# A change to a kernel

A Trainium2 kernel in raw Bass. Each change is traced through the code before it is run; then its result is given, and at the end why.

## The inputs

From the reference program:

~~~python
kernel_name = 'mk_adj_preln_d4_adj_r2_cc2d4e'
~~~

The reference program's inputs, by name, type and shape:

~~~text
x: float32 [8, 1024, 128]
adj: float32 [8, 1024, 1024]
L0_gnn_eps: float32 [1]
L0_gnn_W1: float32 [128, 256]
L0_gnn_b1: float32 [256]
L0_gnn_W2: float32 [256, 128]
L0_gnn_b2: float32 [128]
L1_gnn_W: float32 [128, 128]
L1_gnn_b: float32 [128]
L2_gnn_W_q: float32 [128, 128]
L2_gnn_W_k: float32 [128, 128]
L2_gnn_W_v: float32 [128, 128]
L2_gnn_W_e: float32 [8, 1]
L2_gnn_W_o: float32 [128, 128]
L3_gnn_W: float32 [4, 128, 128]
L3_gnn_w1: float32 [4, 128]
L3_gnn_b1: float32 [4]
L3_gnn_w2: float32 [4, 128]
L3_gnn_b2: float32 [4]
L3_gnn_alpha: float32 [4]
L3_gnn_bias: float32 [4, 128]
~~~

## The kernel

This version passes the check below. Parts that the changes do not touch are left out, as marked.

~~~python
from contextlib import ExitStack
import numpy as np
import concourse.bass as bass
from concourse import mybir
F32 = mybir.dt.float32
BF16 = mybir.dt.bfloat16
I32 = mybir.dt.int32
ALU = mybir.AluOpType
ACT = mybir.ActivationFunctionType
AX = mybir.AxisListType
P = 128
MASKED = -1.0e30
PENALTY = 1.0e9
LN_EPS = 1e-5
TINY = 1e-20
LEAK = 0.2
def graph_layers(nc, x_in, adj, eps0, W1, b1, W2, b2, Wg, bg, Wq, Wk, Wv, We, Wo,
                 W3, w31, b31, w32, b32, alpha, bias3, out, scratch, shifts):
    NB, N, D = x_in.shape
    T = N // P
    C1 = W1.shape[1] // P
    H = We.shape[0]
    HD = D // H
    H3 = W3.shape[0]
    HALF = 512
    NH = N // HALF
    PARTS = 3
    KS = 6 * HD
    RING = 8
    SCALE = float(HD) ** -0.5
    assert D == P and C1 * P == W1.shape[1] and NH == 2 and (T * H + T + T * H3) % RING == 0 and H == 8 and T == 8
    HT = T // 2
    TILES = T * H + T + T * H3
    uses, count = {}, [0] * 4
    def use(unit, *key):
        uses[key] = (unit, count[unit])
        count[unit] += 1
# ... lines 38 to 51 left out
    DIRECT = 2
    MAX_ORDER = [0, 2, 3, 4, 1, 5, 6, 7]
    for h in range(H):
        for i, t in enumerate(MAX_ORDER):
            use((h * T + i + 2) % 4, "max", h, t)
        if h == 5:
            use(2, "maxT", 0)
    use(3, "maxT", 1)
    FOLDS = 6
# ... lines 61 to 90 left out
    for t in range(T):
        use(2 + t % 2, "tail", t)
    with ExitStack() as ctx:
        def sb(name, shape, dt=F32):
            return ctx.enter_context(nc.sbuf_tensor(name, shape, dt))
        def sem(name):
            return ctx.enter_context(nc.semaphore(name))
        U = [ctx.enter_context(nc.psum_tensor(f"U{i}", [P, N], F32)) for i in range(4)]
        ident = sb("ident", [P, P])
        identB = sb("identB", [P, P], BF16)
        identE = sb("identE", [P, P])
        w1 = sb("w1", [P, C1 * P])
        w2 = sb("w2", [P, C1, P])
        b1c = sb("b1c", [P, C1])
        b2r = sb("b2r", [P, P])
        bgr = sb("bgr", [P, P])
        wT = sb("wT", [P, 5, P])
        w3 = sb("w3", [P, H3, P])
        b3r = sb("b3r", [P, H3, P])
        u12 = sb("u12", [P, 2, H3])
        col = sb("col", [P, 64])
        epsc, wec, b31c, b32c, alc = col[:, 0:1], col[:, 1:1 + H], col[:, 10:10 + H3], col[:, 14:14 + H3], col[:, 18:18 + H3]
        oneE, one, wabs, wpos, oma, mhalf = col[:, 22:23], col[:, 23:24], col[:, 24:24 + H], col[:, 32:32 + H], col[:, 40:40 + H3], col[:, 48:48 + T]
        wneg = col[:, 56:56 + H]
        signf = sb("signf", [P, H])
        signi = sb("signi", [P, H], I32)
        adjN = sb("adjN", [P, T, N])
        adjB = adjN[:, :, :].rearrange("p t n -> p (t n)").bitcast(BF16).rearrange("p (t n) -> p t n", t=T)
        mask0 = sb("mask0", [P, N], BF16)
        maskN = [mask0[:, :]] + [adjB[:, t - 1, 0:N] for t in range(1, T)]
        adjT = sb("adjT", [P, T, N])
        pm = sb("pm", [P, 2 * 2 * N])
        hb = pm[:, :].rearrange("p (t c) -> p t c", t=T)
        m0 = sb("m0", [P, N])
        stacks = sb("stacks", [P, 2 * H * N], BF16)
        qs = stacks[:, 0:H * N].rearrange("p (h n) -> p h n", h=H)
        ks = stacks[:, H * N:].rearrange("p (h n) -> p h n", h=H)
        s32 = stacks[:, :].bitcast(F32)
        vals = s32[:, 0:T * H3 * P].rearrange("p (t h d) -> p t h d", t=T, h=H3)
        numT = s32[:, T * H3 * P:].rearrange("p (h n) -> p h n", h=H3)
        ring = sb("ring", [P, RING, N])
        hid = ring[:, 0:C1, :]
        flat = ring[:, :, :].rearrange("p k n -> p (k n)")
        folds = flat.bitcast(BF16).rearrange("p (s k n) -> p s k n", s=2, k=RING)
        wnat = flat[:, 0:5 * P].rearrange("p (k d) -> p k d", k=5)
        w3v = flat[:, N:2 * N].rearrange("p (k h d) -> p k h d", k=2, h=H3)
        utmp = flat[:, 2 * N:2 * N + H3 * P].rearrange("p (h d) -> p h d", h=H3)
        misc = sb("misc", [P, 3 * N])
        parts = misc[:, :].bitcast(BF16).rearrange("p (s k n) -> p s k n", s=2, k=PARTS)
        rho = misc[:, 0:2 * N].rearrange("p (h n) -> p h n", h=2)
        tail = misc[:, :].rearrange("p (k c) -> p k c", c=HALF)
        va = sb("va", [P, T, H, 32])
        denS = va[:, :, :, :].rearrange("p t h c -> p (t h c)").rearrange("p (h n) -> p h n", h=H3)
        xin = sb("xin", [P, T, P])
# ... lines 145 to 148 left out
        caT = sb("caT", [P, N])
        drep = m0[:, :].rearrange("p (t h c) -> p t h c", t=T, h=H3)
        st = sb("st", [P, T, 6])
        mv = sb("mv", [P, T, 2])
# ... lines 153 to 174 left out
        plain_sum = sem("plain_sum")
        mask_ready = sem("mask_ready")
        x_loaded = sem("x_loaded")
        x_taken = sem("x_taken")
        x_based = sem("x_based")
        x_stored = sem("x_stored")
        x_final = sem("x_final")
        full = [sem(f"full{i}") for i in range(4)]
        free = [sem(f"free{i}") for i in range(4)]
        own_stats = sem("own_stats")
        own_main = sem("own_main")
        own_tail = sem("own_tail")
        elu_part = sem("elu_part")
        passed = sem("passed")
        relu_neg = sem("relu_neg")
        mneg_ready = sem("mneg_ready")
        ln_var = sem("ln_var")
        ln_rstd = sem("ln_rstd")
        ln_coef = sem("ln_coef")
        h_ready = sem("h_ready")
        deg_ok = sem("deg_ok")
        parts_own = sem("parts_own")
        parts_ready = sem("parts_ready")
        parts_out = sem("parts_out")
        stacked0 = [sem(f"stacked0_{h}") for h in range(H)]
        stacked = sem("stacked")
        folded = sem("folded")
        shift_out = sem("shift_out")
        shift_in = [sem(f"shift_in{c}") for c in range(2)]
        ones_row = sem("ones_row")
        m0_ready = sem("m0_ready")
        pm_ready = sem("pm_ready")
        pm_used = sem("pm_used")
        mixed = sem("mixed")
        drep_ready = sem("drep_ready")
        weights = sem("weights")
        tile_used = sem("tile_used")
        f2_part = sem("f2_part")
        f2_max = sem("f2_max")
        f2_mid = sem("f2_mid")
        tjdj = sem("tjdj")
        amrep_ready = sem("amrep_ready")
        d_ready = sem("d_ready")
        k_ready = sem("k_ready")
        hb_ready = sem("hb_ready")
        elu_ready = sem("elu_ready")
        elu_sum = sem("elu_sum")
        N_W = 20
        OWN_STATS, OWN_MAIN, OWN_TAIL = 4 + T + 4, 37, 2 * T
        block = ctx.enter_context(nc.Block())
        def wait_full(eng, b, *key):
            u, n = uses[key]
            eng.wait_ge(full[u], b * count[u] + n + 1)
            return U[u]
        def wait_free(b, *key):
            u, n = uses[key]
            nc.tensor.wait_ge(free[u], b * count[u] + n + 1)
            return U[u]
        def wait_read(eng, b, *key):
            u, n = uses[key]
            eng.wait_ge(free[u], b * count[u] + n + 2)
        def wait_fold(eng, b, h, step):
            eng.wait_ge(folded, b * FOLDS * H + fold_order.index((h, step)) + 1)
        def apart(eng):
            eng.sem_inc(passed, 1)
        def freed(ins, *key):
            return ins.then_inc(free[uses[key][0]], 1)
        def filled(ins, *key):
            return ins.then_inc(full[uses[key][0]], 1)
# ... lines 244 to 246 left out
        def row(ap):
            return ap.partition_broadcast(P)
        def graphs(eng, prologue, main, between, epilogue):
            prologue()
            with eng.Fori(0, NB - 1) as b:
                main(b, True)
                between(b)
            main(NB - 1, False)
            epilogue(NB - 1)
        BETWEEN = [("agg", 0), ("tail", 0), ("agg", 1), ("agg", 2), ("tail", 1), ("agg", 3), ("tail", 2), ("agg", 4), ("agg", 5),
# ... lines 257 to 259 left out
        def _(sp):
            n = 0
            def load(dst, src):
                nonlocal n
                n += 1
                sp.dma_start(dst, src).then_inc(w_in, 16)
            def load_adj(b):
                for t in range(T):
                    sp.dma_start(adjN[:, t, :], adj_v[bass.ds(b, 1), t].rearrange("a p m -> (a p) m")).then_inc(adj_in[t], 16)
            def load_x(b):
                sp.dma_start(xin[:, :, :], x_v[bass.ds(b, 1)].rearrange("a p t d -> (a p) t d")).then_inc(x_loaded, 16)
            load_x(0)
            load_adj(0)
            load(w1[:, :], W1)
            load(w2[:, :, :], W2.rearrange("(c p) n -> p c n", p=P))
            for c in range(C1):
                load(b1c[:, c:c + 1], b1[c * P:(c + 1) * P].unsqueeze(1))
            load(b2r[:, :], row(b2))
            load(bgr[:, :], row(bg))
            for i, w in enumerate((Wg, Wq, Wk, Wv, Wo)):
                load(wnat[:, i, :], w)
            load(w3[:, :, :], W3.rearrange("h f o -> f h o"))
            load(b3r[:, :, :].rearrange("p h o -> p (h o)"), row(bias3.rearrange("h o -> (h o)")))
            load(w3v[:, 0, :, :].rearrange("p h o -> p (h o)"), row(w31.rearrange("h o -> (h o)")))
            load(w3v[:, 1, :, :].rearrange("p h o -> p (h o)"), row(w32.rearrange("h o -> (h o)")))
            load(epsc, row(eps0))
            load(wec, row(We.rearrange("h o -> (h o)")))
            load(b31c, row(b31))
            load(b32c, row(b32))
            load(alc, row(alpha))
            assert n == N_W
            def main(b, more):
                wait_read(sp, b, "q")
                apart(sp)
                wait_read(sp, b, "k")
                for h in range(H):
                    for s, dst in enumerate((qs, ks)):
                        sp.dma_start(dst[0:HD, h, :], parts[h * HD:(h + 1) * HD, s, 0, :]).then_inc(stacked0[h], 16)
                for s in range(2):
                    sp.wait_ge(parts_ready, b * 2 + s + 1)
                    sp.dma_start(scratch[s].rearrange("k r n -> r k n"), parts[:, s, :, :]).then_inc(parts_out, 16)
                sp.wait_ge(parts_out, b * 32 + 32)
                for s, dst in ((0, qs), (1, ks)):
                    src = scratch[s].rearrange("k (h d) n -> k d h n", h=H)
                    order = (0, 0, 0, 1, 1, 2) if s == 0 else (0, 1, 2, 0, 1, 0)
                    for i, k in enumerate(order):
                        if i:
                            sp.dma_start(dst[i * HD:(i + 1) * HD, :, :], src[k]).then_inc(stacked, 16)
                for c in range(2):
                    wait_read(sp, b, "maxT", c)
                    sp.dma_start(shifts[c * 4 * N:(c + 1) * 4 * N].rearrange("(k p) -> k p", p=P), mrow[:, c, :]).then_inc(shift_out, 16)
                    sp.wait_ge(shift_out, b * 32 + 16 * c + 16)
                    sp.dma_start(qs[KS:KS + 1, 4 * c:4 * c + 4, :].rearrange("a h n -> a (h n)"),
                                 shifts[c * 4 * N:(c + 1) * 4 * N].unsqueeze(0)).then_inc(shift_in[c], 16)
                if more:
                    for t in MAX_ORDER[-4:]:
                        wait_read(sp, b, "max", H - 1, t)
                        apart(sp)
                    load_adj(b + 1)
                    sp.wait_ge(x_taken, b + 1)
                    apart(sp)
                    load_x(b + 1)
            def store(b):
                sp.wait_ge(x_final, b * T + T)
                apart(sp)
                sp.dma_start(out_v[bass.ds(b, 1)].rearrange("a p t d -> (a p) t d"), hb[:, :, 0:P]).then_inc(x_stored, 16)
            graphs(sp, lambda: None, main, store, store)
            sp.wait_ge(x_stored, NB * 16)
        @block.gpsimd
        def _(pool):
            nc.gpsimd.memset(ident[:, :], 0.0).then_inc(setup_pool, 1)
            nc.gpsimd.memset(one, 1.0).then_inc(setup_pool, 1)
            nc.gpsimd.memset(mhalf, -0.5).then_inc(setup_pool, 1)
            pool.wait_ge(setup_pool, 3)
            nc.gpsimd.affine_select(out=ident[:, :], in_=ident[:, :], compare_op=ALU.not_equal, fill=1.0,
                                    base=0, pattern=[[-1, P]], channel_multiplier=1).then_inc(setup_pool, 1)
            pool.wait_ge(setup_pool, 4)
            pool.wait_ge(w_in, 16 * N_W)
            def norm(b, k):
                for half in range(2):
                    c = slice(half * HT, half * HT + HT)
                    pool.wait_ge(ln_var, b * 8 + 2 * k + half + 1)
                    nc.gpsimd.tensor_tensor(rstd[:, c], ve[:, c], mhalf[:, c], ALU.pow).then_inc(ln_rstd, 1)
            def stats(b):
                norm(b, 0)
                pool.wait_ge(deg_ok, b * 2 + 1)
                nc.gpsimd.tensor_tensor(dpos, degc, mhalf, ALU.pow).then_inc(deg_ok, 1)
                pool.wait_ge(h_ready, b * 4 * T + T)
                nc.gpsimd.tensor_tensor(xin[:, :, :], xin[:, :, :], b2r[:, :].unsqueeze(1).to_broadcast([P, T, P]), ALU.add).then_inc(x_based, 1)
            def main(b, more):
                norm(b, 1)
                norm(b, 2)
                for s, (name, src) in enumerate((("q", tmpT), ("k", m0))):
                    wait_read(pool, b, name)
                    nc.gpsimd.tensor_tensor(src[:, :], src[:, :], parts[:, s, 0, :], ALU.subtract).then_inc(parts_own, 1)
                    pool.wait_ge(parts_own, b * 4 + 2 * s + 1)
                    apart(pool)
                    nc.gpsimd.tensor_copy(parts[:, s, 1, :], src[:, :]).then_inc(parts_own, 1)
                    pool.wait_ge(parts_own, b * 4 + 2 * s + 2)
                    nc.gpsimd.tensor_tensor(parts[:, s, 2, :], src[:, :], parts[:, s, 1, :], ALU.subtract).then_inc(parts_ready, 1)
                pool.wait_ge(parts_ready, b * 2 + 2)
                apart(pool)
                nc.gpsimd.memset(ks[KS:KS + 1, :, :], 1.0).then_inc(ones_row, 1)
                pool.wait_ge(ones_row, b + 1)
                for j in range(T):
                    if j:
                        pool.wait_ge(pm_ready, b * T + j)
                    else:
                        pool.wait_ge(parts_ready, b * 2 + 2)
                    apart(pool)
                    nc.gpsimd.tensor_scalar(m0[:, :], adjT[:, j, :], 0.0, MASKED, ALU.is_equal, ALU.mult).then_inc(m0_ready, 1)
                    pool.wait_ge(m0_ready, b * T + j + 1)
                    if j >= 2:
                        pool.wait_ge(pm_used, b * T + j - 1)
                    s = (j % 2) * 2 * N
                    nc.gpsimd.tensor_tensor(pm[:, s:s + N], m0[:, :], adjT[:, j, :], ALU.add)
                    nc.gpsimd.tensor_tensor(pm[:, s + N:s + 2 * N], m0[:, :], adjT[:, j, :], ALU.subtract).then_inc(pm_ready, 1)
                norm(b, 3)
                pool.wait_ge(f2_part, b + 1)
                apart(pool)
                nc.gpsimd.partition_all_reduce(f2x, f2p, P, bass.bass_isa.ReduceOp.max).then_inc(f2_max, 1)
                pool.wait_ge(h_ready, b * 4 * T + 4 * T)
                pool.wait_ge(pm_used, b * T + T)
                for t in range(T):
                    nc.gpsimd.tensor_tensor(hb[:, t, :].rearrange("p (h d) -> p h d", h=H3), b3r[:, :, :],
                                            hN[:, t, :].unsqueeze(1).to_broadcast([P, H3, P]), ALU.add).then_inc(hb_ready, 1)
                if more:
                    stats(b + 1)
            def elu_sums(b, t):
                o = 3 * (t % 2)
                pool.wait_ge(elu_ready, b * T + t + 1)
                nc.gpsimd.tensor_tensor(tail[:, o, :], tail[:, o + 1, :], tail[:, o + 2, :], ALU.add).then_inc(elu_part, 1)
                pool.wait_ge(elu_part, b * 2 * T + 2 * t + 1)
                nc.gpsimd.tensor_tensor(tail[:, o, 0:2 * P], tail[:, o, 0:2 * P], tail[:, o, 2 * P:4 * P], ALU.add).then_inc(elu_part, 1)
                pool.wait_ge(elu_part, b * 2 * T + 2 * t + 2)
                nc.gpsimd.tensor_tensor(tail[:, o, 0:P], tail[:, o, 0:P], tail[:, o, P:2 * P], ALU.add).then_inc(elu_sum, 1)
            def between(b):
                for t in range(T):
                    elu_sums(b, t)
                pool.wait_ge(x_stored, b * 16 + 16)
            graphs(pool, lambda: stats(0), main, between, lambda b: [elu_sums(b, t) for t in range(T)])
        @block.scalar
        def _(act):
            act.wait_ge(w_in, 16 * N_W)
            act.wait_ge(setup_pe, 1)
            nc.scalar.activation(wT[:, :, :].rearrange("p k o -> p (k o)"), U[0][:, 0:5 * P], ACT.Copy).then_inc(setup_pe, 1)
            def normalise(b, k, src):
                for t in range(T):
                    if t % HT == 0:
                        act.wait_ge(ln_coef, b * 8 + 2 * k + t // HT + 1)
                    nc.scalar.activation(hN[:, t, :], src[:, t, :], ACT.Relu, bias=nm[:, t:t + 1],
                                         scale=rstd[:, t:t + 1]).then_inc(h_ready, 1)
            def sums(b, t):
                act.wait_ge(adj_max, b * T + t + 1)
                nc.scalar.activation(tmpT[:, :], adjN[:, t, :], ACT.Copy, accum_out=asum[:, t:t + 1]).then_inc(plain_sum, 1)
                act.wait_ge(plain_sum, b * T + t + 1)
                nc.scalar.activation(tmpT[:, :], adjN[:, t, :], ACT.Exp, bias=namax[:, t:t + 1],
                                     accum_out=esum[:, t:t + 1]).then_inc(adj_sum, 1)
                act.wait_ge(adj_sum, b * T + t + 1)
            def adj_turned(b, m, before=None):
                if before is not None:
                    act.wait_ge(mixed, before * T * H3 + (H3 - 1) * T + m + 1)
                to_sbuf(b, adjT[:, m, :], "adjT", m)
            def to_sbuf(b, dst, *key):
                u = wait_full(act, b, *key)
                freed(nc.scalar.activation(dst, u[:, :], ACT.Copy), *key)
            def hidden(b):
                for c in range(C1):
                    u = wait_full(act, b, "hid", c)
                    freed(nc.scalar.activation(hid[:, c, :], u[:, :], ACT.Relu, bias=b1c[:, c:c + 1]), "hid", c)
            def exp_rho(b, h):
                u = wait_full(act, b, "f1", h)
                if h >= 2:
                    act.wait_ge(mixed, b * T * H3 + (h - 1) * T)
                freed(nc.scalar.activation(rho[:, h % 2, :], u[:, :], ACT.Exp, bias=cb[:, h:h + 1],
                                           scale=-(1.0 - LEAK)), "f1", h)
            def shift_row(b, c):
                u = wait_full(act, b, "maxT", c)
                freed(nc.scalar.activation(mrow[:, c, :], u[0:4 * T, 0:P], ACT.Copy), "maxT", c)
# ... lines 439 to 500 left out
            def elus(b, t):
                o = 3 * (t % 2)
                wait_read(act, b, "tail", t)
                if t >= 2:
                    act.wait_ge(elu_sum, b * T + t - 1)
                nc.scalar.activation(tail[:, o + 1, :], tail[:, o, :], ACT.Relu, scale=-1.0).then_inc(relu_neg, 1)
                act.wait_ge(relu_neg, b * T + t + 1)
                nc.scalar.activation(tail[:, o + 1, :], tail[:, o + 1, :], ACT.Exp, scale=-1.0)
                nc.scalar.activation(tail[:, o + 2, :], tail[:, o, :], ACT.Relu).then_inc(elu_ready, 1)
            def between(b):
                for what, t in BETWEEN:
                    if what == "tail":
                        elus(b, t)
                    elif what == "agg out":
                        to_sbuf(b + 1, tmpT[:, :], "agg", 0)
                    elif what == "hid":
                        hidden(b + 1)
            def prologue():
                for t in range(T):
                    sums(0, t)
                normalise(0, 0, xin)
                for t in range(T):
                    adj_turned(0, t)
                to_sbuf(0, tmpT[:, :], "agg", 0)
                hidden(0)
            graphs(act, prologue, main, between, lambda b: [elus(b, t) for t in range(T)])
        @block.tensor
        def _(pe):
# ... lines 529 to 537 left out
            w3_all = w3[:, :, :].rearrange("p h o -> p (h o)")
            def half(ap, i):
                return ap[:, i * HALF:(i + 1) * HALF]
            def halves(u, lhsT, rhs):
                for i in range(NH):
                    last = pe.matmul(half(u, i), lhsT, half(rhs, i), start=True, stop=True)
                return last
            def aggregate(b, i, m, diag):
                u = wait_free(b, "agg", i) if m == 0 else U[uses["agg", i][0]]
                pe.wait_ge(h_ready, b * 4 * T + i * T + m + 1)
                for k in range(NH):
                    pe.matmul(half(u, k), hN[:, m, :], half(adjT[:, m, :], k), start=(m == 0), stop=False, skip_group_check=True)
                last = pe.matmul(u[:, m * P:(m + 1) * P], hN[:, m, :], diag, start=False, stop=(m == T - 1), skip_group_check=True)
                if m == T - 1:
                    filled(last, "agg", i)
            def node_rows(b, lhs, weights_T, *key):
                for k in range(2):
                    u = wait_free(b, *key, k)
                    for t in range(HT):
                        n = k * HT + t
                        last = pe.matmul(u[:, t * P:(t + 1) * P], lhs[:, n * P:(n + 1) * P], weights_T, start=True, stop=True)
                    filled(last, *key, k)
            def features_up(b, k, *key):
                u = wait_free(b, *key)
                for t in range(T):
                    pe.wait_ge(h_ready, b * 4 * T + k * T + t + 1)
                    last = pe.transpose(u[:, t * P:(t + 1) * P], hN[:, t, :], ident[:, :])
                filled(last, *key)
            def made(b, *key):
                wait_read(pe, b, *key)
            def turn_adj(b, m):
                u = wait_free(b, "adjT", m)
                for t in range(T):
                    if m == 0:
                        pe.wait_ge(adj_in[t], b * 16 + 16)
                    last = pe.transpose(u[:, t * P:(t + 1) * P], adjN[:, t, m * P:(m + 1) * P], ident[:, :])
                filled(last, "adjT", m)
            def aggregate_0(b, m):
                aggregate(b, 0, m, identE[:, :])
            def hidden(b):
                made(b, "agg", 0)
                for c in range(C1):
                    u = wait_free(b, "hid", c)
                    filled(halves(u, w1[:, c * P:(c + 1) * P], tmpT), "hid", c)
            def mlp_out(b):
                for c in range(C1):
                    made(b, "hid", c)
                for k in range(2):
                    u = wait_free(b, "mlp", k)
                    for t in range(HT):
                        n = k * HT + t
                        for c in range(C1):
                            last = pe.matmul(u[:, t * P:(t + 1) * P], hid[:, c, n * P:(n + 1) * P], w2[:, c, :], start=(c == 0), stop=(c == C1 - 1))
                    filled(last, "mlp", k)
            def attend(b, j, g, k):
                pv = U[uses["pv", g][0]]
                if k == 0:
                    pe.wait_ge(weights, b * (T * H + T) + j * H + 4 * g + 4)
                for h4 in range(4):
                    h = 4 * g + h4
                    last = pe.matmul(pv[32 * h4:32 * h4 + 32, k * HALF:(k + 1) * HALF], va[:, j, h, :],
                                     half(ring[:, (j * H + h) % RING, :], k),
                                     start=(j == 0), stop=(j == T - 1), tile_position=(0, 32 * h4), skip_group_check=True)
                if k == 1:
                    last.then_inc(tile_used, 4)
            def sum_columns(b, h, j):
                d = wait_free(b, "den", h) if j == 1 else U[uses["den", h][0]]
                n = T * H + T + h * T + j
                for par in range(2):
                    for k in range(NH):
                        c = 32 * (par * NH + k)
                        last = pe.matmul(d[c:c + 32, 0:HALF], drep[:, j - 1 + par, h, :], half(ring[:, (n - 1 + par) % RING, :], k),
                                         start=(j == 1), stop=(j == T - 1), tile_position=(0, c), skip_group_check=True)
                last.then_inc(tile_used, 2)
            def turn_sums(b, h):
                u = wait_free(b, "denT", h)
                made(b, "den", h)
                for c in range(HALF // P):
                    last = pe.matmul(u[:, c * 4:c * 4 + 4], denS[:, h, c * P:(c + 1) * P], ident[:, 0:P:32], start=True, stop=True)
                filled(last, "denT", h)
            def f1_rows(b, h):
                u = wait_free(b, "f1", h)
                filled(halves(u, u12[:, 0, h:h + 1].to_broadcast([P, P]), hT), "f1", h)
            def main(b, more):
                for m in range(T):
                    aggregate(b, 1, m, ident[:, :])
                made(b, "agg", 1)
                node_rows(b, tmpT, wT[:, 0, :], "lin1")
                features_up(b, 2, "hT", 2)
                made(b, "hT", 2)
                u = wait_free(b, "q")
                filled(halves(u, wT[:, 1, :], hT), "q")
                u = wait_free(b, "k")
                filled(halves(u, wT[:, 2, :], hT), "k")
                u = wait_free(b, "v")
                for t in range(T):
                    last = pe.matmul(u[:, t * P:(t + 1) * P], hT[:, t * P:(t + 1) * P], wT[:, 3, :], start=True, stop=True)
                filled(last, "v")
                for h in range(H):
                    pe.wait_ge(stacked0[h], b * 32 + 32)
                    for t in MAX_ORDER:
                        u = wait_free(b, "max", h, t)
                        for i in range(NH):
                            last = pe.matmul(half(u, i), qs[0:HD, h, t * P:(t + 1) * P], half(ks[0:HD, h, :], i), start=True, stop=t < DIRECT)
                        if t >= DIRECT:
                            if h == 0:
                                pe.wait_ge(mask_ready, b * T + t + 1)
                            for i in range(NH):
                                last = pe.matmul(half(u, i), identB[:, :], half(maskN[t], i), start=False, stop=True)
                        filled(last, "max", h, t)
                    if h == 5:
                        turn_shifts(b, 0)
                turn_shifts(b, 1)
                pe.wait_ge(stacked, b * 160 + 160)
                pe.wait_ge(ones_row, b + 1)
                made(b, "v")
                for g in range(2):
                    wait_free(b, "pv", g)
                for j in range(T):
                    for g in range(2):
                        if j == 0:
                            pe.wait_ge(shift_in[g], b * 16 + 16)
                        before = (j, 0) if g else (j - 1, 1)
                        for h4 in range(4):
                            h = 4 * g + h4
                            u = wait_free(b, "score", j, h)
                            filled(halves(u, ks[0:KS + 1, h, j * P:(j + 1) * P], qs[0:KS + 1, h, :]), "score", j, h)
                            if before[0] >= 0 and h4 >= 2:
                                attend(b, *before, h4 - 2)
                attend(b, T - 1, 1, 0)
                attend(b, T - 1, 1, 1)
                pe.wait_ge(tile_used, b * TILES + T * H)
                pe.sem_inc(full[uses["pv", 0][0]], 1)
                pe.sem_inc(full[uses["pv", 1][0]], 1)
                for g, src in ((0, tmpT), (1, hT)):
                    u = wait_free(b, "oN", g)
                    made(b, "pv", g)
                    for t in range(T):
                        last = pe.transpose(u[:, t * P:(t + 1) * P], src[:, t * P:(t + 1) * P], ident[:, :])
                    filled(last, "oN", g)
                u = wait_free(b, "oT")
                made(b, "oN", 0)
                made(b, "oN", 1)
                for t in range(T):
                    last = pe.transpose(u[:, t * P:(t + 1) * P], hN[:, t, :], ident[:, :])
                filled(last, "oT")
                made(b, "oT")
                node_rows(b, hT, wT[:, 4, :], "wo")
                features_up(b, 3, "hT", 3)
                made(b, "hT", 3)
                u = wait_free(b, "f2")
                for t in range(T):
                    last = pe.matmul(u[:, t * H3:(t + 1) * H3], hT[:, t * P:(t + 1) * P], u12[:, 1, :], start=True, stop=True)
                filled(last, "f2")
                u = wait_free(b, "amax")
                pe.wait_ge(amrep_ready, b + 1)
                for t in range(T):
                    last = pe.transpose(u[:, t * P:(t + 1) * P], m0[:, t * P:(t + 1) * P], ident[:, :])
                filled(last, "amax")
                f1_rows(b, 0)
                f1_rows(b, 1)
                def softmax_adj(j):
                    u = wait_free(b, "ca") if j == 0 else U[uses[("ca",)][0]]
                    n = T * H + j
                    pe.wait_ge(weights, b * (T * H + T) + n + 1)
                    for k in range(NH):
                        last = pe.matmul(half(u, k), hN[:, j, :], half(ring[:, n % RING, :], k), start=(j == 0), stop=(j == T - 1),
                                         skip_group_check=True)
                    last.then_inc(tile_used, 1)
                for t in range(T):
                    u = wait_free(b, "fts", t)
                    filled(pe.matmul(u[:, 0:H3 * P], hT[:, t * P:(t + 1) * P], w3_all, start=True, stop=True), "fts", t)
                    if t:
                        softmax_adj(t - 1)
# ... lines 712 to 714 left out
                pe.wait_ge(drep_ready, b + 1)
                made(b, "fts", T - 2)
                made(b, "fts", T - 1)
                for h in range(H3):
                    u = wait_free(b, "num", h)
                    for j in range(T):
                        pe.wait_ge(mixed, b * T * H3 + h * T + j + 1)
                        for k in range(NH):
                            last = pe.matmul(half(u, k), vals[:, j, h, :], half(ring[:, (T * H + T + h * T + j) % RING, :], k),
                                             start=(j == 0), stop=(j == T - 1), skip_group_check=True)
                        if j == T - 1:
                            filled(last, "num", h)
# ... lines 727 to 739 left out
            def turn_shifts(b, c):
                u = wait_free(b, "maxT", c)
                pe.wait_ge(mneg_ready, b * 2 + c + 1)
                apart(pe)
                filled(pe.transpose(u[0:4 * T, 0:P], mneg[:, 4 * c:4 * c + 4, :].rearrange("p h t -> p (h t)"), ident[:, :]), "maxT", c)
            def finish_rows(b, t):
                u = wait_free(b, "tail", t)
                if t == 0:
                    made(b, "ca")
                    for h in range(H3):
                        made(b, "num", h)
                for h in range(H3):
                    pe.transpose(u[:, h * P:(h + 1) * P], numT[:, h, t * P:(t + 1) * P], ident[:, :])
                filled(pe.matmul(u[:, HALF:2 * HALF], caT[:, t * P:(t + 1) * P], w3_all, start=True, stop=True), "tail", t)
            def between(b):
                for what, t in BETWEEN:
                    if what == "tail":
                        finish_rows(b, t)
                    elif what == "agg":
                        aggregate_0(b + 1, t)
                    elif what == "hid":
                        hidden(b + 1)
                    elif what == "mlp":
                        mlp_out(b + 1)
            def prologue():
                for t in range(T):
                    turn_adj(0, t)
                for m in range(T):
                    aggregate_0(0, m)
                hidden(0)
                mlp_out(0)
            graphs(pe, prologue, main, between, lambda b: [finish_rows(b, t) for t in range(T)])
        @block.vector
        def _(dve):
            V = nc.vector
            k = [0]
            def setup(ins):
                k[0] += 1
                ins.then_inc(own_main, 1)
                dve.wait_ge(own_main, k[0])
            dve.wait_ge(w_in, 16 * N_W)
            dve.wait_ge(setup_pool, 4)
            setup(V.tensor_scalar(oneE, epsc, 1.0, None, ALU.add))
            setup(V.tensor_copy(identB[:, :], ident[:, :]))
            setup(V.tensor_scalar(identE[:, :], ident[:, :], oneE, None, ALU.mult))
            setup(V.tensor_scalar(wneg, wec, -1.0, None, ALU.mult))
            setup(V.tensor_tensor(wabs, wec, wneg, ALU.max))
            setup(V.tensor_scalar(wabs, wabs, TINY, None, ALU.max))
            setup(V.tensor_scalar(wpos, wec, 0.0, None, ALU.max))
            setup(V.tensor_scalar(signf[:, :], wec, 0.0, float(N), ALU.is_lt, ALU.mult))
            setup(V.tensor_copy(signi[:, :], signf[:, :]))
            setup(V.tensor_scalar(oma, alc, -1.0, 1.0, ALU.mult, ALU.add))
            for i in range(2):
                setup(V.tensor_tensor(utmp[:, :, :], w3[:, :, :], w3v[:, i, :, :], ALU.mult))
                setup(V.tensor_reduce(u12[:, i, :], utmp[:, :, :], AX.X, ALU.add))
            dve.sem_inc(setup_dve, 3)
            SET = k[0]
            sign = [dve.value_load(signi[0:1, h:h + 1], min_val=0, max_val=N) for h in range(H)]
            chains = {"stats": (own_stats, OWN_STATS, 0),
                      "main": (own_main, OWN_MAIN, SET), "tail": (own_tail, OWN_TAIL, 0)}
            steps = {}
            def begin(b, phase):
                steps[phase] = [b, 0]
            def own(phase, ins):
                s, per_graph, base = chains[phase]
                steps[phase][1] += 1
                b, c = steps[phase]
                ins.then_inc(s, 1)
                s_at = b * per_graph + base + c
                dve.wait_ge(s, s_at)
            def end(phase):
                assert steps[phase][1] == chains[phase][1], (phase, steps[phase][1])
            def own_freed(b, ins, *key):
                freed(ins, *key)
                wait_read(dve, b, *key)
            def layer_norm(b, i, src, phase, ready=None, with_degree=False):
                for k in range(2):
                    if ready:
                        ready(k)
                    for t in range(k * HT, k * HT + HT):
                        last = V.bn_stats(st[:, t, :], src[:, t, :])
                    own(phase, last)
                    apart(dve)
                    for t in range(k * HT, k * HT + HT):
                        last = V.bn_aggr(mv[:, t, :], st[:, t, :])
                    own(phase, last)
                    c = slice(k * HT, k * HT + HT)
                    V.tensor_scalar(ve[:, c], mv[:, c, 1], LN_EPS, None, ALU.add).then_inc(ln_var, 1)
                for k in range(2):
                    c = slice(k * HT, k * HT + HT)
                    dve.wait_ge(ln_rstd, b * 8 + 2 * i + k + 1)
                    if with_degree:
                        own(phase, V.tensor_tensor(rstd[:, c], rstd[:, c], dinv[:, c], ALU.mult))
                    V.scalar_tensor_tensor(nm[:, c], mv[:, c, 0], -1.0, rstd[:, c], ALU.mult, ALU.mult).then_inc(ln_coef, 1)
            def half_nodes(u):
                return u[:, 0:HALF].rearrange("p (t d) -> p t d", t=HT)
            def adj_max_tile(b, t):
                dve.wait_ge(adj_in[t], b * 16 + 16)
                own("stats", V.tensor_reduce(amax[:, t:t + 1], adjN[:, t, :], AX.X, ALU.max))
                V.tensor_scalar(namax[:, t:t + 1], amax[:, t:t + 1], -1.0, None, ALU.mult).then_inc(adj_max, 1)
            def first_norm(b):
                dve.wait_ge(x_loaded, b * 16 + 16)
                layer_norm(b, 0, xin, "stats")
            def degrees(b):
                dve.wait_ge(adj_sum, b * T + T)
                own("stats", V.tensor_scalar(deg, asum, 1.0, None, ALU.add))
                V.tensor_scalar(degc, deg, 1e-30, None, ALU.max).then_inc(deg_ok, 1)
                dve.wait_ge(deg_ok, b * 2 + 2)
                own("stats", V.tensor_scalar(deg, deg, 0.0, None, ALU.is_gt))
                own("stats", V.tensor_tensor(dinv, deg, dpos, ALU.mult))
                own("stats", V.reciprocal(re, esum))
                end("stats")
            def masks(b):
                wait_full(dve, b, "adjT", T - 1)
                for t in range(T):
                    if t:
                        dve.wait_ge(mask_ready, b * T + t)
                    V.tensor_scalar(maskN[t], adjN[:, t, :], 0.0, MASKED, ALU.is_equal, ALU.mult).then_inc(mask_ready, 1)
            def layer_0(b):
                dve.wait_ge(x_based, b + 1)
                for k in range(2):
                    u = wait_full(dve, b, "mlp", k)
                    c = slice(k * HT, (k + 1) * HT)
                    freed(V.tensor_tensor(x[:, c, :], xin[:, c, :], half_nodes(u), ALU.add), "mlp", k)
            def main(b, more):
                begin(b, "main")
                layer_norm(b, 1, x, "main", ready=lambda k: wait_read(dve, b, "mlp", k), with_degree=True)
                dve.sem_inc(x_taken, 1)
                for k in range(2):
                    c = slice(k * HT, (k + 1) * HT)
                    u = wait_full(dve, b, "lin1", k)
                    ins = V.tensor_tensor(hN[:, c, :], half_nodes(u), dinv[:, c].unsqueeze(2).to_broadcast([P, HT, P]), ALU.mult)
                    own_freed(b, ins, "lin1", k)
                    own("main", V.tensor_tensor(hN[:, c, :], hN[:, c, :], bgr[:, :].unsqueeze(1).to_broadcast([P, HT, P]), ALU.add))
                    own("main", V.scalar_tensor_tensor(x[:, c, :], hN[:, c, :], 0.0, x[:, c, :], ALU.max, ALU.add))
                layer_norm(b, 2, x, "main")
                u = wait_full(dve, b, "k")
                V.tensor_copy(parts[:, 1, 0, :], u[:, :])
                freed(V.tensor_copy(m0[:, :], u[:, :]), "k")
                def fold(h, step):
                    width = HALF >> max(step - 1, 0)
                    if step < 2:
                        wait_read(dve, b, "max", h, DIRECT + 3 * step + 2)
                        f = folds[:, h % 2, 3 * step:3 * step + 3, :]
                    else:
                        wait_fold(dve, b, h, step - 1)
                        f = folds[:, h % 2, 0:T - DIRECT, :]
                    if step == FOLDS - 1:
                        ins = V.tensor_reduce(mx[:, h, DIRECT:T], f[:, :, 0:2 * width], AX.X, ALU.max)
                    else:
                        ins = V.tensor_tensor(f[:, :, 0:width], f[:, :, 0:width], f[:, :, width:2 * width], ALU.max)
                    ins.then_inc(folded, 1)
                def direct_max(h, t):
                    u = wait_full(dve, b, "max", h, t)
                    apart(dve)
                    freed(V.tensor_tensor_reduce(u[:, :], u[:, :], maskN[t], 1.0, 3.0 * MASKED, ALU.add, ALU.max,
                                                 mx[:, h, t:t + 1]), "max", h, t)
                def shifts_of(c):
                    wait_fold(dve, b, 4 * c + 3, FOLDS - 1)
                    wait_read(dve, b, "max", 4 * c + 3, DIRECT - 1)
                    g = slice(4 * c, 4 * c + 4)
                    own("main", V.tensor_tensor(mneg[:, g, :], wpos[:, g].unsqueeze(2).to_broadcast([P, 4, T]),
                                                amax.unsqueeze(1).to_broadcast([P, 4, T]), ALU.mult))
                    own("main", V.tensor_tensor(mneg[:, g, :], mneg[:, g, :], mx[:, g, :], ALU.add))
                    V.tensor_scalar(mneg[:, g, :], mneg[:, g, :], -1.0, None, ALU.mult).then_inc(mneg_ready, 1)
                for h in range(H):
                    direct_max(h, 0)
# ... lines 907 to 921 left out
                for j in range(T):
                    dve.wait_ge(pm_ready, b * T + j + 1)
                    for h in range(H):
# ... lines 925 to 928 left out
                        ins = V.scalar_tensor_tensor(ring[:, n % RING, :], pm[:, bass.ds(sign[h] + (j % 2) * 2 * N, N)],
                                                     wabs[:, h:h + 1], u[:, :], ALU.mult, ALU.add)
                        freed(ins, "score", j, h)
                    wait_read(dve, b, "score", j, H - 2)
                    wait_read(dve, b, "score", j, H - 1)
                    dve.sem_inc(pm_used, 1)
                dve.wait_ge(pm_ready, b * T + T)
                V.tensor_copy(m0[:, :].rearrange("p (t d) -> p t d", t=T), amax.unsqueeze(2).to_broadcast([P, T, P])).then_inc(amrep_ready, 1)
                own("main", V.tensor_tensor(r2[:, :, :], oma.unsqueeze(2).to_broadcast([P, H3, T]), re.unsqueeze(1).to_broadcast([P, H3, T]), ALU.mult))
                for g in range(2):
                    u = wait_full(dve, b, "oN", g)
                    o4 = u[:, :].rearrange("p (t h d) -> p t h d", t=T, h=4)
                    own("main", V.reciprocal(rden[:, :, :], o4[:, :, :, HD]))
                    for hh in range(4):
                        ins = V.tensor_tensor(hN[:, :, (g * 4 + hh) * HD:(g * 4 + hh + 1) * HD], o4[:, :, hh, 0:HD],
                                              rden[:, :, hh].unsqueeze(2).to_broadcast([P, T, HD]), ALU.mult)
                    own_freed(b, ins, "oN", g)
                def add_wo(k):
                    u = wait_full(dve, b, "wo", k)
                    c = slice(k * HT, (k + 1) * HT)
                    own_freed(b, V.tensor_tensor(x[:, c, :], x[:, c, :], half_nodes(u), ALU.add), "wo", k)
                layer_norm(b, 3, x, "main", ready=add_wo)
                u = wait_full(dve, b, "f2")
                own_freed(b, V.tensor_tensor(f2[:, :, :], u[:, 0:T * H3].rearrange("p (t h) -> p t h", t=T),
                                             b32c.unsqueeze(1).to_broadcast([P, T, H3]), ALU.add), "f2")
                V.tensor_reduce(f2p, f2[:, :, :].rearrange("p t h -> p h t"), AX.X, ALU.max).then_inc(f2_part, 1)
                dve.wait_ge(f2_max, b + 1)
                own("main", V.tensor_tensor(cb, b31c, f2x, ALU.add))
# ... lines 957 to 973 left out
                for h in range(H3):
                    wait_read(dve, b, "f1", h)
                    own("main", V.tensor_scalar(rho[:, h % 2, :], rho[:, h % 2, :], 1.0, None, ALU.min))
                    for j in range(T):
# ... lines 978 to 981 left out
                        V.scalar_tensor_tensor(ring[:, n % RING, :], rho[:, h % 2, :], tj[:, j, h:h + 1], adjT[:, j, :],
                                               ALU.max, ALU.mult).then_inc(mixed, 1)
                        if more and h < 2 and j % 2 == 0:
                            adj_max_tile(b + 1, h * HT + j // 2)
# ... lines 986 to 995 left out
            def columns(b, h):
                u = wait_full(dve, b, "denT", h)
                d4 = u[:, 0:16].rearrange("p (c g) -> p c g", g=4)
                for k in range(NH):
                    last = V.tensor_copy(den[:, h, k * 4:k * 4 + 4], d4[:, :, k])
                own("main", last)
                for k in range(NH):
                    last = V.tensor_tensor(den[:, h, k * 4:k * 4 + 4], den[:, h, k * 4:k * 4 + 4], d4[:, :, NH + k], ALU.add)
                own_freed(b, last, "denT", h)
# ... lines 1005 to 1018 left out
            def finish(b, t):
                o = 3 * (t % 2)
                dve.wait_ge(elu_sum, b * T + t + 1)
                own("tail", V.tensor_scalar(tail[:, o, 0:P], tail[:, o, 0:P], 1.0 / H3, -1.0, ALU.mult, ALU.add))
                V.tensor_tensor(hb[:, t, 0:P], x[:, t, :], tail[:, o, 0:P], ALU.add).then_inc(x_final, 1)
                dve.wait_ge(x_final, b * T + t + 1)
            def between(b):
                begin(b, "tail")
                masks(b + 1)
                for what, t in BETWEEN:
                    if what == "tail":
                        combine(b, t)
                finish(b, T - 2)
                finish(b, T - 1)
                end("tail")
                layer_0(b + 1)
            def prologue():
                begin(0, "stats")
                for t in range(T):
                    adj_max_tile(0, t)
                first_norm(0)
                degrees(0)
                masks(0)
                layer_0(0)
            def epilogue(b):
                begin(b, "tail")
                for t in range(T):
                    combine(b, t)
                finish(b, T - 2)
                finish(b, T - 1)
                end("tail")
            graphs(dve, prologue, main, between, epilogue)
_INS = ['x', 'adj', 'L0_gnn_eps', 'L0_gnn_W1', 'L0_gnn_b1', 'L0_gnn_W2', 'L0_gnn_b2', 'L1_gnn_W', 'L1_gnn_b',
        'L2_gnn_W_q', 'L2_gnn_W_k', 'L2_gnn_W_v', 'L2_gnn_W_e', 'L2_gnn_W_o', 'L3_gnn_W', 'L3_gnn_w1', 'L3_gnn_b1',
        'L3_gnn_w2', 'L3_gnn_b2', 'L3_gnn_alpha', 'L3_gnn_bias']
def kernel(**inputs):
# ... lines 1055 to 1060 left out
    for name in _INS:
        a = _np.ascontiguousarray(inputs[name])
        arrays[f"in_{name}"] = a
        args.append(nc.dram_tensor(f"in_{name}", a.shape, _mybir.dt.from_np(a.dtype), kind="ExternalInput").ap())
    shape = inputs['x'].shape
    out = nc.dram_tensor("out_x", shape, _mybir.dt.float32, kind="ExternalOutput").ap()
    scratch = nc.dram_tensor("scratch_qk_parts", (2, 3, shape[2], shape[1]), _mybir.dt.bfloat16, kind="Internal").ap()
    shifts = nc.dram_tensor("scratch_shifts", (inputs['L2_gnn_W_e'].shape[0] * shape[1],), _mybir.dt.bfloat16, kind="Internal").ap()
# ... lines 1069 to 1072 left out
~~~

## The check

Each version is built for the chip and then run in the instruction-level simulator with its race detector on. The run must end, and the outputs must be finite and agree with the reference within bounds. A version can fail by a data race, a semaphore race, a deadlock, NaN or inf, wrong values, a read of memory that it has not written, or a refusal by the build. The simulator fills memory that was never written with NaN and refuses most reads of bytes that still belong to an earlier tile.

## Change 1, to the kernel above

~~~diff
--- before.py
+++ after.py
@@ -112,11 +112,13 @@
         epsc, wec, b31c, b32c, alc = col[:, 0:1], col[:, 1:1 + H], col[:, 10:10 + H3], col[:, 14:14 + H3], col[:, 18:18 + H3]
         oneE, one, wabs, wpos, oma, mhalf = col[:, 22:23], col[:, 23:24], col[:, 24:24 + H], col[:, 32:32 + H], col[:, 40:40 + H3], col[:, 48:48 + T]
         wneg = col[:, 56:56 + H]
+        headm = sb("headm", [P, H])
         signf = sb("signf", [P, H])
         signi = sb("signi", [P, H], I32)
         adjN = sb("adjN", [P, T, N])
         adjB = adjN[:, :, :].rearrange("p t n -> p (t n)").bitcast(BF16).rearrange("p (t n) -> p t n", t=T)
         mask0 = sb("mask0", [P, N], BF16)
+        kh = [adjB[:, h, N:2 * N] for h in range(H)]
         maskN = [mask0[:, :]] + [adjB[:, t - 1, 0:N] for t in range(1, T)]
         adjT = sb("adjT", [P, T, N])
         pm = sb("pm", [P, 2 * 2 * N])
@@ -196,7 +198,7 @@
         parts_own = sem("parts_own")
         parts_ready = sem("parts_ready")
         parts_out = sem("parts_out")
-        stacked0 = [sem(f"stacked0_{h}") for h in range(H)]
+        k_head = sem("k_head")
         stacked = sem("stacked")
         folded = sem("folded")
         shift_out = sem("shift_out")
@@ -289,12 +291,6 @@
             load(alc, row(alpha))
             assert n == N_W
             def main(b, more):
-                wait_read(sp, b, "q")
-                apart(sp)
-                wait_read(sp, b, "k")
-                for h in range(H):
-                    for s, dst in enumerate((qs, ks)):
-                        sp.dma_start(dst[0:HD, h, :], parts[h * HD:(h + 1) * HD, s, 0, :]).then_inc(stacked0[h], 16)
                 for s in range(2):
                     sp.wait_ge(parts_ready, b * 2 + s + 1)
                     sp.dma_start(scratch[s].rearrange("k r n -> r k n"), parts[:, s, :, :]).then_inc(parts_out, 16)
@@ -303,8 +299,7 @@
                     src = scratch[s].rearrange("k (h d) n -> k d h n", h=H)
                     order = (0, 0, 0, 1, 1, 2) if s == 0 else (0, 1, 2, 0, 1, 0)
                     for i, k in enumerate(order):
-                        if i:
-                            sp.dma_start(dst[i * HD:(i + 1) * HD, :, :], src[k]).then_inc(stacked, 16)
+                        sp.dma_start(dst[i * HD:(i + 1) * HD, :, :], src[k]).then_inc(stacked, 16)
                 for c in range(2):
                     wait_read(sp, b, "maxT", c)
                     sp.dma_start(shifts[c * 4 * N:(c + 1) * 4 * N].rearrange("(k p) -> k p", p=P), mrow[:, c, :]).then_inc(shift_out, 16)
@@ -634,11 +629,11 @@
                     last = pe.matmul(u[:, t * P:(t + 1) * P], hT[:, t * P:(t + 1) * P], wT[:, 3, :], start=True, stop=True)
                 filled(last, "v")
                 for h in range(H):
-                    pe.wait_ge(stacked0[h], b * 32 + 32)
+                    pe.wait_ge(k_head, b * H + h + 1)
                     for t in MAX_ORDER:
                         u = wait_free(b, "max", h, t)
                         for i in range(NH):
-                            last = pe.matmul(half(u, i), qs[0:HD, h, t * P:(t + 1) * P], half(ks[0:HD, h, :], i), start=True, stop=t < DIRECT)
+                            last = pe.matmul(half(u, i), parts[:, 0, 0, t * P:(t + 1) * P], half(kh[h], i), start=True, stop=t < DIRECT)
                         if t >= DIRECT:
                             if h == 0:
                                 pe.wait_ge(mask_ready, b * T + t + 1)
@@ -648,7 +643,7 @@
                     if h == 5:
                         turn_shifts(b, 0)
                 turn_shifts(b, 1)
-                pe.wait_ge(stacked, b * 160 + 160)
+                pe.wait_ge(stacked, b * 192 + 192)
                 pe.wait_ge(ones_row, b + 1)
                 made(b, "v")
                 for g in range(2):
@@ -781,6 +776,7 @@
             dve.wait_ge(setup_pool, 4)
             setup(V.tensor_scalar(oneE, epsc, 1.0, None, ALU.add))
             setup(V.tensor_copy(identB[:, :], ident[:, :]))
+            setup(V.tensor_reduce(headm[:, :], ident[:, :].rearrange("p (h d) -> p h d", h=H), AX.X, ALU.add))
             setup(V.tensor_scalar(identE[:, :], ident[:, :], oneE, None, ALU.mult))
             setup(V.tensor_scalar(wneg, wec, -1.0, None, ALU.mult))
             setup(V.tensor_tensor(wabs, wec, wneg, ALU.max))
@@ -875,7 +871,9 @@
                 layer_norm(b, 2, x, "main")
                 u = wait_full(dve, b, "k")
                 V.tensor_copy(parts[:, 1, 0, :], u[:, :])
-                freed(V.tensor_copy(m0[:, :], u[:, :]), "k")
+                own_freed(b, V.tensor_copy(m0[:, :], u[:, :]), "k")
+                for h in range(H):
+                    V.tensor_scalar(kh[h], parts[:, 1, 0, :], headm[:, h:h + 1], None, ALU.mult).then_inc(k_head, 1)
                 def fold(h, step):
                     width = HALF >> max(step - 1, 0)
                     if step < 2:
~~~

### Trace

1. The diff, hunk by hunk.
   - SBUF: `headm` [P, 8] fp32 is new. `kh[h] = adjB[:, h, N:2 * N]` names the upper half of each `adjN` tile.
   - Semaphores: the eight `stacked0` become one `k_head`.
   - SP `main`: `wait_read(sp, b, "q")`, `apart(sp)`, `wait_read(sp, b, "k")` and 16 small DMAs into `qs`/`ks` rows 0 to 15 go.
   - SP stacks: `if i:` goes, so six DMAs per side increment `stacked`.
   - PE: the max matmuls wait on `k_head` and read `parts[:, 0, 0, ...]` and `kh[h]` over 128 rows.
   - PE: the wait on `stacked` becomes `b * 192 + 192`.
   - DVE setup: one reduce writes `headm`.
   - DVE `main`: the m0 copy becomes `own_freed`, and eight `tensor_scalar` write `kh[h]`.

2. Does `headm` hold the right mask? `ident[:, :].rearrange("p (h d) -> p h d", h=H)` is [128, 8, 16], and the sum over X is 1 exactly where p // 16 = h. Partition 0 gives head 0, 70 gives head 4, 127 gives head 7. The removed DMAs took `parts[h * HD:(h + 1) * HD, ...]` for head h, the same blocks. `dve.wait_ge(setup_pool, 4)` orders `ident` before the reduce, and `setup` waits for the result. The extra increment of `own_main` enters `SET = k[0]`, which is the base of the "main" chain, so its targets move together. `headm` adds 32 bytes per partition.

3. Is the product the same? K is now 128, but rows of `kh[h]` outside head h are 0 times a finite bf16, so the sum is the same 16 products. Stationary [128, 128] bf16 and moving [128, 512] bf16 into fp32 PSUM are legal TensorE operands, one bank per half. The masked group still opens with `start=True` and adds `identB` with `start=False`. Values agree.

4. Do `kh` and `maskN` overlap? `maskN[t]` is columns 0:N of tile t-1, and `kh[h]` is N:2N of tile h. They are disjoint; N bf16 columns are 2048 bytes of a 4096-byte row for N = 1024.

5. Are earlier readers of `adjN` done before `kh` is written? ACT's sums finish before `dve.wait_ge(adj_sum, b * T + T)` in `degrees`. PE's transposes finish before `wait_full(dve, b, "adjT", T - 1)`, since matmuls complete in order. The mask reads are earlier on the same DVE queue; the last, tile 7, precedes many own-semaphore waits in two layer norms. The writes are ordered behind the reads.

6. Can the next adjacency load overwrite `kh` too soon? `load_adj(b + 1)` follows `wait_read(sp, b, "max", H - 1, t)` for the last four of `MAX_ORDER`, which occupy all four units. Each read follows its matmul's completion, and all earlier matmuls completed before those. The last use, h = 7, is thus finished. Closed for b = 0, a middle graph and the last one, which loads nothing.

7. Is `parts[:, 1, 0, :]` landed before DVE reads it? The Trainium skill's VectorE page warns that a same-engine read after write needs a wait or an intervening op. `own_freed` waits for the m0 copy, queued behind the parts copy, so the wait covers it. `own_freed` does not touch the chain count, so `OWN_MAIN` = 37 is undisturbed. The scalar `headm[:, h:h + 1]` is a legal [P, 1] pointer.

8. Do the counts agree? `k_head` grows by 8 per graph from one engine in queue order: b = 0 waits 1 to 8, b = 1 waits 9 to 16. `stacked` grows by 12 * 16 = 192 per graph, matching the new wait. Both `order` tuples begin with 0, so rows 0 to 15 receive part 0 as before, from scratch after `parts_out` reaches 32.

9. Are the waits removed from SP still reached for the stack writes? Pool does `wait_read(pool, b, name)` for "q" and "k" before it raises `parts_ready`, and SP waits for both values of `parts_ready`. The scratch DMAs therefore still follow the evacuations of q and k. The qs/ks writes now begin later than before, so no earlier reader of `stacks` is newly exposed.

10. Who orders PE's new read of `parts[:, 0, 0, ...]`? The old chain was q evacuated, SP's `wait_read(sp, b, "q")`, DMA, `stacked0[h]`, PE. The new one is `pe.wait_ge(k_head, b * H + h + 1)`. That is raised by DVE after `wait_full(dve, b, "k")` and its two copies. `full` of "k" is raised by PE's own matmuls, and DVE waits nowhere in this stretch on q's evacuation. So `k_head` covers `parts[:, 1, 0, :]` only. The copy of q is in none of the printed DVE lines; ACT's `main` is left out, and pool's `wait_read(pool, b, name)` on "q" shows that freeing "q" is the signal that publishes q.

11. Could another PE wait cover q? PE prints no `made(b, "q")`. "k" and "v" use `wait_free` on their own units, and `made(b, "v")` comes after all max matmuls. The first max matmul uses unit (0 + 0 + 2) % 4 = 2, and `wait_free(b, "max", 0, 0)` waits only for the previous user of unit 2. If that user is "q", its evacuation is covered; otherwise the order is missing unless that user's evacuation follows q's on the same engine. The unit table for q, k and v is left out. The second max use is unit 3 and the third unit 0, but the read of `parts[:, 0, 0, 0:P]` already happens in the first.

12. What follows if unit 2 does not belong to q? DVE takes k from PSUM and raises `k_head` 1 while the other copy of q may still be writing. PE then loads `parts[:, 0, 0, 0:P]` with nothing ordering the write: a data race on SBUF, met in the first graph at h = 0, t = 0. `mask_ready` cannot help, as DVE raised it much earlier and it says nothing about q.

13. Is later overwriting of `parts` safe? `rho` and `tail` share `misc`, but `rho` is written after `wait_full(act, b, "f1", h)`, which PE raises long after the max matmuls. Only the first read stands open.

14. Weighing: mask, counts, aliasing and stack data close. The one open place is that a removed block carried the wait on "q" and its replacement carries only k. The printed lines show no replacement, and only an unseen unit assignment could supply one by accident. The forecast is a data race between the write of `parts[:, 0, 0, :]` and the first max matmul, with real doubt.

Verdict before the run: it fails with a data race (chance of passing: 44 in 100).

### Result

The version failed with a data race.

~~~text
RaceCondition: Single-core race (core 0)
READ(misc) without proper synchronization with prior op WRITE(misc) which is Activation instruction #55, but this READ is only synchronized with Activation instructions through #54.
Prior Instruction I-796 : ACT Activation wait:S[full3]>=R[Activation_tmp_793] out=[dt.bfloat16@misc_set:[[6144, 128], [1, 1024]]] in=[dt.float32@U3_set:[[1024, 128], [1, 1024]], 0, 0.25, 0] func=ActivationFunctionType.Copy 
Current Instruction I-2380 :  PE Matmult wait:S[free2]>=R[PE_tmp_2348] out=[dt.float32@U2_set:[[1024, 128], [1, 512]]] in=[dt.bfloat16@adjN_set+1024:[[16384, 128], [1, 512]], dt.bfloat16@misc_set:[[6144, 128], [1, 128]]] start_tensor_calc=True stop_tensor_calc=True tile_size=(128, 128) tile_position=(0, 0) 
~~~

## Trying a fix

Step 10 found it: PE's I-2380, waiting on `free2`, reads `misc`, the `parts[:, 0, 0, 0:P]` operand, while ACT's I-796 (#55, from U3, scale 0.25) writes it; PE is synchronized only through #54. The repair must restore the wait on "q" removed from SP, on PE.

~~~diff
--- before.py
+++ after.py
@@ -629,4 +629,5 @@
                     last = pe.matmul(u[:, t * P:(t + 1) * P], hT[:, t * P:(t + 1) * P], wT[:, 3, :], start=True, stop=True)
                 filled(last, "v")
+                made(b, "q")
                 for h in range(H):
                     pe.wait_ge(k_head, b * H + h + 1)
~~~

`made(b, "q")` waits for the count of `free` that Pool already awaits before reading `parts[:, 0, 0, :]`, so ACT's write is ordered before all max matmuls of each graph. No increment is added and no space is used. The old chain through SP needed the same evacuation, so no new cycle is likely. The remaining risk is a fault that the first one hid, in the reuse of `adjN` or in the next graph. Chance of passing: 88 in 100.

The patched version passed the check.

The run confirms that one PE wait on q's release closes the race, and no second fault showed; the patched version was not run on a chip. The patch cures the fault: every head's max matmul reads `parts[:, 0, 0, ...]`, so one wait before the loop adds no unneeded order. It gives up no part of the change. PE is not the only place where the wait could stand: a DVE wait on q's release before it raises `k_head` would order PE's read too (not run).

## Why change 1 failed

PE's read of a buffer must be ordered after the write that filled it, and a semaphore raised by DVE after k alone cannot supply that order for q. In the passing kernel SP's `wait_read(sp, b, "q")` came before its DMAs, and PE's wait on `stacked0[h]` carried that order on. The engines run independently, and unsynchronised access is a real hazard by the Trainium skill's architecture page, so on a chip PE could load old `misc` bytes (not run).

The trace in hindsight. The forecast was right. Step 10 decided it: `k_head` "covers `parts[:, 1, 0, :]` only". Step 11 left q's unit open because the table is left out. The message settles the doubt: the writer drains U3 while the first max matmul fills U2, and no other PE wait covered the write by accident. The ACT lines that write q are left out too; the patched version's pass bears out that q's release covers that write.

To carry over. When an engine starts to read a buffer directly instead of through a DMA copy, list every producer wait that the removed DMA carried and find each again on the new reader or on a chain of waits that reaches it; a semaphore for one operand (here k) does not by itself publish the other (q).
